# A change to a kernel

A Trainium2 kernel in raw Bass. Each change is traced through the code before it is run; then its result is given, and at the end why.

## The inputs

From the reference program:

~~~python
kernel_name = 'mk_adj_preln_d2_adj_r2_4ba3f4'
_drawn_inputs = setup_inputs
def setup_inputs(seed: int=0):
    np.random.seed(seed)
    _w = jnp.asarray
    def _rec_inputs():
        import jax
        import jax.numpy as jnp
        _gk = jax.random.key(seed)
        x = -0.0005207 + 1.001 * jax.random.normal(jax.random.fold_in(_gk, 1), (4096, 128), jnp.float32)
        _a = jax.random.bernoulli(jax.random.fold_in(_gk, 2), 0.000488281, (4096, 4096))
        adj = _a.astype(jnp.int32)
        return (x, adj)
    x, adj = _rec_inputs()
    def _L0_gnn_setup():
        import jax, jax.numpy as jnp
        import numpy as np
        N, IN_DIM, OUT_DIM = (4096, 128, 128)
        NEG_INF = -1000000000.0
        key = jax.random.key(seed)
        k1, k2, k3, k4 = jax.random.split(key, 4)
        X = jax.random.normal(k1, (N, IN_DIM), dtype=jnp.float32)
        A = jax.random.randint(k2, (N, N), 0, 2).astype(jnp.int32)
        W_fc = jax.random.normal(k3, (IN_DIM, OUT_DIM), dtype=jnp.float32) * (1.0 / np.sqrt(IN_DIM))
        b_fc = jnp.zeros((OUT_DIM,), dtype=jnp.float32)
        w_att = jax.random.normal(k4, (2 * OUT_DIM,), dtype=jnp.float32) * (1.0 / np.sqrt(2 * OUT_DIM))
        b_att = jnp.zeros((), dtype=jnp.float32)
        return {'X': X, 'A': A, 'W_fc': W_fc, 'b_fc': b_fc, 'w_att': w_att, 'b_att': b_att}
    _L0_gnn_all = _L0_gnn_setup()
    _L0_gnn_in = {k: v for k, v in _L0_gnn_all.items() if k in ('W_fc', 'b_fc', 'w_att', 'b_att')}
    del _L0_gnn_all
    def _L1_gnn_setup():
        import jax, jax.numpy as jnp
        import numpy as np
        NUM_HEADS = 4
        ALPHA = 0.2
        NEG_INF = -9000000000000000.0
        LN_EPS = 1e-05
        key = jax.random.key(seed)
        k_x, k_adj, k_W, k_a, k_g, k_b = jax.random.split(key, 6)
        N, Fin, Fout = (2048, 128, 128)
        head_dim = Fout // NUM_HEADS
        x = jax.random.normal(k_x, (N, Fin), dtype=jnp.float32)
        adj = jax.random.randint(k_adj, (N, N), 0, 2, dtype=jnp.int32)
        lim_W = 1.414 * np.sqrt(6.0 / (Fin + Fout))
        W = jax.random.uniform(k_W, (Fin, Fout), jnp.float32, -lim_W, lim_W)
        lim_a = 1.414 * np.sqrt(6.0 / (2 * head_dim + 1))
        a = jax.random.uniform(k_a, (2 * head_dim, 1), jnp.float32, -lim_a, lim_a)
        gamma = jax.random.normal(k_g, (Fout,), dtype=jnp.float32) * 0.1 + 1.0
        beta = jax.random.normal(k_b, (Fout,), dtype=jnp.float32) * 0.1
        return {'x': x, 'adj': adj, 'W': W, 'a': a, 'gamma': gamma, 'beta': beta}
    _L1_gnn_all = _L1_gnn_setup()
    _L1_gnn_in = {k: v for k, v in _L1_gnn_all.items() if k in ('W', 'a', 'gamma', 'beta')}
    del _L1_gnn_all
    return {'x': x, 'adj': adj, 'L0_gnn_W_fc': _L0_gnn_in['W_fc'], 'L0_gnn_b_fc': _L0_gnn_in['b_fc'], 'L0_gnn_w_att': _L0_gnn_in['w_att'], 'L0_gnn_b_att': _L0_gnn_in['b_att'], 'L1_gnn_W': _L1_gnn_in['W'], 'L1_gnn_a': _L1_gnn_in['a'], 'L1_gnn_gamma': _L1_gnn_in['gamma'], 'L1_gnn_beta': _L1_gnn_in['beta']}
def setup_inputs(seed=0):
    import zlib
    import numpy as np
    out = dict(_drawn_inputs(seed))
    spreads = {'L0_gnn_b_fc': (0.0, 0.1)}
    factors = {}
    for name, (base, spread) in spreads.items():
        noise = np.random.default_rng([zlib.crc32(name.encode()), seed]).standard_normal(out[name].shape)
        drawn = base * np.exp(spread * noise) if base else spread * noise
        out[name] = jnp.asarray(drawn.astype(out[name].dtype))
    for name, factor in factors.items():
        out[name] = (out[name] * factor).astype(out[name].dtype)
    return out
~~~

## The kernel

This version passes the check below. Parts that the changes do not touch are left out, as marked.

~~~python
import concourse.bass as bass
from concourse import mybir
from contextlib import ExitStack
def gnn_two_layers(nc, x, adj, w_fc, b_fc, w_att, b_att, w1, a1, gamma, beta, out):
    f32 = mybir.dt.float32
    bf16 = mybir.dt.bfloat16
    f16 = mybir.dt.float16
    f8 = mybir.dt.float8e4
    i32 = mybir.dt.int32
    u32 = mybir.dt.uint32
    u16 = mybir.dt.uint16
    i8 = mybir.dt.int8
# ... lines 13 to 15 left out
    AX = mybir.AxisListType.X
    N, D = x.shape
    P = 128
    NB = N // P
    NT = NB // 2
    HEADS = 4
    DH = D // HEADS
    C0 = D + 1
    W0 = 3 * C0 + 1
    C1 = DH + 1
    W1 = 3 * C1
    E0, E1 = D + 2, D + 2 * HEADS
    HALF = N // 2
# ... lines 29 to 32 left out
    BANK = 512
# ... lines 34 to 36 left out
    x1_dram = nc.dram_tensor("x1_rows", (P, NT, 2 * D), f32, kind="Internal").ap()
    si_dram = nc.dram_tensor("si_rows", (HEADS * NB, P), f32, kind="Internal").ap()
    ctx = ExitStack()
    with ctx:
        def sb(name, shape, dt):
            return ctx.enter_context(nc.sbuf_tensor(name, shape, dt))
        def sem(name):
            return ctx.enter_context(nc.semaphore(name))
# ... lines 45 to 61 left out
        hx = sb("hx", [P, NB, E1], f32)
        arena_a = sb("arena_a", [P, 40960], u8)
        stage = [part(arena_a, q * 8192, [HALF], i32) for q in range(4)]
        mask = [part(arena_a, 32768 + q * 2048, [HALF], u8) for q in range(2)]
# ... lines 66 to 75 left out
        v0_parts = v0[:, :, 0:3 * C0].rearrange("p j (c s) -> p j c s", s=3)
        xin = part(arena_b, 0, [NB, D], f32)
# ... lines 78 to 81 left out
        raw0 = part(arena_b, 18432, [NB, 6], f32)
# ... lines 83 to 90 left out
        xb = part(arena_c, 0, [2, 2, D], f32)
        tmp = part(arena_c, 0, [GB, C1], f32)
        arena_d = sb("arena_d", [P, 2 * E0 * 4], u8)
        wx0 = part(arena_d, 0, [E0], f32)
        bias0 = part(arena_d, E0 * 4, [E0], f32)
        ac = part(arena_d, 0, [HEADS, 2, NB], f32)
        ident = sb("ident", [P, P], f32)
        ident_h = sb("ident_h", [P, P], f16)
        ones = sb("ones", [P, P], f32)
        wx1 = sb("wx1", [P, E1], f32)
        hsum0 = sb("hsum0", [P, D], f32)
# ... lines 102 to 104 left out
        agg = sb("agg", [P, 2, C0], f32)
        cent = sb("cent", [P, 2, D], f32)
        hT = sb("hT", [P, 2, D], f32)
        stats = sb("stats", [P, 2, 6], f32)
        mv = sb("mv", [P, NB, 2], f32)
        std = sb("std", [P, NB], f32)
        rstd = sb("rstd", [P, NB], f32)
        bd = sb("bd", [P, HEADS, NB, 2], f32)
        nsj = sb("nsj", [P, HEADS, NB], f32)
        lone = sb("lone", [P, NB], f32)
        fac = sb("fac", [P, NB], f32)
        wj = sb("wj", [P, NB], f32)
        small = sb("small", [P, 16], f32)
        eps = sb("eps", [P, 1], f32)
        max_neg = sb("max_neg", [P, 1], f32)
# ... lines 120 to 125 stand in the diff
        siT = hT[:, 1, :]
        den = hT[:, 1, :].rearrange("p (h b) -> p h b", b=NB)
        si_flat = agg[:, :, :].rearrange("p k c -> p (k c)")[:, 0:HEADS * NB]
        ps = ctx.enter_context(nc.psum_tensor("ps", [P, 8 * BANK], f32))
        ps_words = [ps[:, k * BANK:(k + 1) * BANK].bitcast(f16) for k in range(2)]
        ps_l0 = [[ps[:, (2 + 2 * u + k) * BANK:(2 + 2 * u + k) * BANK + W0] for k in range(2)]
                 for u in range(2)]
        ps_l0_pair = [ps[:, (2 + 2 * u) * BANK:(4 + 2 * u) * BANK].rearrange("p (k c) -> p k c", k=2)
# ... lines 134 to 139 stand in the diff
        w_in = sem("w_in")
        wa1_zero = sem("wa1_zero")
        zeros = sem("zeros")
        consts = sem("consts")
        adj_in = [sem(f"adj_in{q}") for q in range(4)]
        xb_in = [sem(f"xb_in{u}") for u in range(2)]
        x1_stored = [sem(f"x1_stored{u}") for u in range(2)]
        stats_made = sem("stats_made")
# ... lines 148 to 155 left out
        h0_made = sem("h0_made")
        hsum_done = sem("hsum_done")
        hsum_read = sem("hsum_read")
# ... lines 159 to 165 left out
        wj_made = sem("wj_made")
        one_made = sem("one_made")
# ... lines 168 to 173 stand in the diff
        l0_done = sem("l0_done")
        l0_read = sem("l0_read")
        epi = sem("epi")
        x1_made = sem("x1_made")
        mv_made = sem("mv_made")
        std_made = sem("std_made")
        rstd_made = sem("rstd_made")
        cent_made = sem("cent_made")
        cent_T = sem("cent_T")
        hT_made = sem("hT_made")
        proj_done = sem("proj_done")
        h1_made = sem("h1_made")
# ... lines 186 to 195 left out
        hsum1_done = sem("hsum1_done")
# ... lines 197 to 202 left out
        pv_done = sem("pv_done")
# ... lines 204 to 211 left out
        o_stats = sem("o_stats")
# ... lines 213 to 220 left out
        o_made = sem("o_made")
        o_out = [sem(f"o_out{k}") for k in range(2)]
# ... lines 223 to 228 stand in the diff
        OG = 4
# ... lines 230 to 235 stand in the diff
        o_raw = part(arena_a, 8704, [NB, 6], f32)
        def flat(ap):
            return ap.rearrange("p a c -> p (a c)")
        def row(t3, b, cols=None):
            v = t3[:, bass.ds(b, 1), :] if cols is None else t3[:, bass.ds(b, 1), cols]
            return flat(v)
        def wait_value(eng, signal, value):
            eng.wait_ge(signal, value).then_inc(waits_passed, 1)
        def mean_variance(dve, raw, done):
# ... lines 245 to 248 left out
            nc.vector.tensor_tensor(mv[:, :, 1], raw[:, :, 2], raw[:, :, 5], ALU.add).then_inc(done, 1)
            dve.wait_ge(done, 3)
            nc.vector.tensor_scalar(mv[:, :, 0], total, 0.5, None, ALU.mult).then_inc(done, 1)
            nc.vector.tensor_tensor(gap2, gap, gap, ALU.mult).then_inc(done, 1)
            nc.vector.tensor_scalar(mv[:, :, 1], mv[:, :, 1], 1.0 / D, None, ALU.mult).then_inc(done, 1)
            dve.wait_ge(done, 6)
            nc.vector.scalar_tensor_tensor(out=mv[:, :, 1], in0=gap2, scalar=0.25, in1=mv[:, :, 1],
                                           op0=ALU.mult, op1=ALU.add).then_inc(done, 1)
        block = ctx.enter_context(nc.Block())
# ... lines 258 to 288 stand in the diff
            si_v = si_dram.rearrange("(h g b) m -> h g (b m)", h=HEADS, g=2)
            def rows(h, g):
                sp.dma_start(srow[g], si_v[h, g].partition_broadcast(P)).then_inc(srow_in[g], 16)
            rows(0, 0)
            rows(0, 1)
            with sp.Fori(1, HEADS) as h:
                for g in range(2):
                    wait_value(sp, cmp_act, h * (2 * NU) + (g + 1 - 2) * NU)
# ... lines 297 to 316 left out
        def _(pool):
            nc.gpsimd.memset(wa1, 0.0).then_inc(wa1_zero, 1)
            nc.gpsimd.memset(ident[:, :], 0.0).then_inc(zeros, 1)
            nc.gpsimd.memset(ident_h[:, :], 0.0).then_inc(zeros, 1)
            nc.gpsimd.memset(ones[:, :], 1.0).then_inc(consts, 1)
            nc.gpsimd.memset(eps[:, :], EPS).then_inc(consts, 1)
            nc.gpsimd.memset(hsum1[:, :, DH:C1], float(N)).then_inc(head_out, 2)
            pool.wait_ge(zeros, 2)
# ... lines 325 to 330 stand in the diff
                prod = prod_pool.rearrange("p j b c -> p (j b) c")
                base = h * (NCH * V1_LINKS) + c * V1_LINKS
                def link(ins, k):
                    ins.then_inc(v1_chain, 1)
                    wait_value(pool, v1_chain, base + k)
                if not isinstance(h, int) or c > 0:
                    wait_value(pool, v1_made, h * NCH + c)
                bd_h = bd[:, bass.ds(h, 1), js, :].rearrange("p a j b -> p (a j) b")
                nc.gpsimd.tensor_copy(prod_pool[:, :, :, DH], bd_h)
                for b in range(2):
                    last = nc.gpsimd.tensor_tensor(prod_pool[:, :, b, 0:DH], hx[:, js, bass.ds(h * DH, DH)],
# ... lines 342 to 352 left out
                def link(ins, k):
                    ins.then_inc(fin_chain, 1)
                    wait_value(pool, fin_chain, (h * 2 + g) * FIN + k)
# ... lines 356 to 388 left out
        def _(act):
# ... lines 390 to 401 left out
                    act.dma_start(wa1[h * DH:(h + 1) * DH, k * HEADS + h:k * HEADS + h + 1],
                                  a1[k * DH:(k + 1) * DH, :]).then_inc(w_in, 16)
# ... lines 404 to 424 stand in the diff
                        adj_word[:, (q % 2) * (NT // 2):(q % 2 + 1) * (NT // 2),
# ... lines 426 to 456 stand in the diff
            for k, t_k in enumerate((t_b, t_c)):
                nc.scalar.activation(ac[:, :, k, :], t_k, ACT.Exp).then_inc(exps_made, 1)
            act.wait_ge(si_T, 1)
            nc.scalar.activation(siT, ps[:, 2 * BANK:2 * BANK + P], ACT.Copy).then_inc(siT_made, 1)
            with act.Fori(0, HEADS) as h:
                for g in range(2):
                    wait_value(act, srow_in[g], h * 16 + 16)
                    with act.Fori(0, NU // 2) as jj:
                        for k in range(2):
                            act.wait_ge(q_made, h * (2 * NU) + g * NU + jj * 2 + k + 1)
                            for p in range(k + 1):
                                last = nc.scalar.activation(
# ... lines 469 to 474 left out
            for n in range(NOG):
# ... lines 476 to 478 left out
                for b in range(OG):
                    B = n * OG + b
                    last = nc.scalar.activation(o_y_buf[k][:, b, :], hx[:, B, 0:D], ACT.Identity,
                                                scale=rstd[:, B:B + 1], bias=o_bias[:, B:B + 1])
                last.then_inc(o_norm, 1)
# ... lines 484 to 491 stand in the diff
            dve.wait_ge(consts, 4)
            nc.vector.tensor_scalar(bcol_wide, ones[:, :], bcol, None, ALU.mult).then_inc(bcol_made, 1)
            dve.wait_ge(w_T, 1)
            nc.vector.tensor_copy(wt, ps_t).then_inc(wt_made, 1)
            dve.wait_ge(wx_done, 1)
            at = 7 * BANK
            nc.vector.tensor_copy(wx0[:, D:E0], ps[:, at:at + 2])
            nc.vector.tensor_copy(wx1[:, D:E1], ps[:, at + 2:at + 2 + 2 * HEADS])
            nc.vector.tensor_copy(bias0[:, :], ps[:, at + 16:at + 16 + E0]).then_inc(wx_made, 1)
            dve.wait_ge(std0_made, 1)
            nc.vector.reciprocal(rstd[:, :], std[:, :]).then_inc(rstd0_made, 1)
            dve.wait_ge(rstd0_made, 1)
            dve.wait_ge(wx_made, 1)
            def center(t):
                for k in range(2):
                    last = nc.vector.tensor_scalar(row(xin, t * 2 + k), row(xin, t * 2 + k),
# ... lines 508 to 525 stand in the diff
            dve.wait_ge(max_row, 1)
            nc.vector.reduce_max(small[0:1, 2:3], ps[0:1, 6 * BANK:6 * BANK + P], AX).then_inc(max_one, 1)
            dve.wait_ge(max_all, 1)
            nc.vector.tensor_scalar(max_neg[:, :], ps[:, 7 * BANK:7 * BANK + 1], -1.0, None, ALU.mult)\
# ... lines 530 to 532 left out
            nc.vector.tensor_scalar(std[:, :], fac[:, :], max_neg[:, :], None, ALU.subtract)\
                .then_inc(fac_steps, 1)
            dve.wait_ge(fac_steps, 2)
# ... lines 536 to 634 stand in the diff
            nc.vector.reduce_max(max4[:, :], sj, AX).then_inc(tr_max, 1)
            nc.vector.tensor_copy(si_flat.rearrange("p (h j) -> p h j", j=NB), si).then_inc(si_flat_made, 1)
            nc.vector.tensor_scalar(nsj[:, :, :], sj, -1.0, None, ALU.mult).then_inc(q_made, 2)
            dve.wait_ge(q_made, 2)
            dve.wait_ge(tr_pe, 1)
            nc.vector.reduce_max(small[0:HEADS, 0:1], ps[0:HEADS, 6 * BANK:6 * BANK + P], AX)\
# ... lines 641 to 663 left out
            with dve.Fori(0, HEADS) as h:
                for g in range(2):
# ... lines 666 to 684 left out
                    for n in range(BANKS):
# ... lines 686 to 689 left out
                        nc.vector.tensor_reduce(
                            res[g][:, 2 * n:2 * n + 2].rearrange("p a b c -> p (a b c)"),
                            ps_acc[:, n, 0:4 * W1].rearrange("p (c s) -> p c s", s=3), AX, ALU.add)\
                            .then_inc(bank_read, 1)
            dve.wait_ge(head_out, 2 * HEADS + 2)
            nc.vector.reciprocal(den, den).then_inc(o_rden, 1)
            dve.wait_ge(o_rden, 1)
            for h in range(HEADS):
                cols = hx[:, :, h * DH:(h + 1) * DH]
                last = nc.vector.tensor_tensor(cols, cols, den[:, h, :].unsqueeze(2)
# ... lines 700 to 707 stand in the diff
            nc.vector.reciprocal(rstd[:, :], std[:, :]).then_inc(o_rstd, 1)
            dve.wait_ge(o_rstd, 1)
            nc.vector.scalar_tensor_tensor(out=o_bias, in0=mv[:, :, 0], scalar=-1.0, in1=rstd[:, :],
                                           op0=ALU.mult, op1=ALU.mult).then_inc(o_bias_made, 1)
# ... lines 712 to 721 left out
        def _(pe):
            pe.wait_ge(w_in, 16 * (8 + 2 * HEADS))
            pe.wait_ge(consts, 4)
            for k, w in enumerate((wx0, wx1)):
                last = nc.tensor.transpose(ps_t[:, k, :], w[:, 0:D], ident[:, :])
            last.then_inc(w_T, 1)
            pe.wait_ge(wt_made, 1)
            pe.wait_ge(bcol_made, 1)
            at = 7 * BANK
            for o, n, lhsT, rhs in ((0, 2, wt[:, 0, :], wa0), (2, 2 * HEADS, wt[:, 1, :], wa1),
# ... lines 732 to 772 stand in the diff
                    pe.wait_ge(packed, n + 1)
                    if n >= 2:
                        pe.wait_ge(adj_kept, n - 1)
                    for a in range(NT // 2):
                        last = nc.tensor.transpose(ps_words[hf][:, a * P:(a + 1) * P],
                                                   words[hf][:, a * P:(a + 1) * P], ident_h[:, :])
                    last.then_inc(transposed, 1)
            def aggregate(B):
                s = B // 2
                pe.wait_ge(adj_kept, 2 * B + 2)
# ... lines 783 to 810 stand in the diff
                             start=True, stop=True).then_inc(tr_pe, 1)
            pe.wait_ge(si_flat_made, 1)
            nc.tensor.transpose(ps[:, 2 * BANK:2 * BANK + P], si_flat, ident[:, :]).then_inc(si_T, 1)
# ... lines 814 to 823 stand in the diff
                    for jt in range(NU):
                        k = jt % 2
                        if g == 0 and jt % (CH // 2) == 0:
                            wait_value(pe, v1_made, h * NCH + jt // (CH // 2) + 1)
# ... lines 828 to 871 left out
~~~

## The check

Each version is built for the chip and then run in the instruction-level simulator with its race detector on. The run must end, and the outputs must be finite and agree with the reference within bounds. A version can fail by a data race, a semaphore race, a deadlock, NaN or inf, wrong values, a read of memory that it has not written, or a refusal by the build. The simulator fills memory that was never written with NaN and refuses most reads of bytes that still belong to an earlier tile.

## Change 1, to the kernel above

~~~diff
--- before.py
+++ after.py
@@ -120,6 +120,7 @@
         max4 = sb("max4", [P, HEADS], f32)
         diag4 = sb("diag4", [HEADS, HEADS], f32)
         batt = sb("batt", [P, 1], f32)
+        colsum = bd[:, :, :, :].rearrange("p h j k -> p (h j k)")[:, 0:D]
         t_a = cent[:, 0, :].rearrange("p (h b) -> p h b", b=NB)
         t_b = cent[:, 1, :].rearrange("p (h b) -> p h b", b=NB)
         t_c = hT[:, 0, :].rearrange("p (h b) -> p h b", b=NB)
@@ -134,6 +135,9 @@
                       for u in range(2)]
         ps_t = ps[:, 6 * BANK:6 * BANK + 2 * D].rearrange("p (k c) -> p k c", k=2)
         ps_p = ps[:, 7 * BANK:7 * BANK + 2 * E1].rearrange("p (k c) -> p k c", k=2)
+        ps_t2 = [ps_t, ps[:, 4 * BANK:4 * BANK + 2 * D].rearrange("p (k c) -> p k c", k=2)]
+        ps_p2 = [ps_p, ps[:, 5 * BANK:5 * BANK + 2 * E1].rearrange("p (k c) -> p k c", k=2)]
+        hT2 = [hT[:, :, :], cent[:, :, :]]
         ps_acc = ps[:, :].rearrange("p (b c) -> p b c", c=BANK)
         waits_passed = sem("waits_passed")
         x_in = sem("x_in")
@@ -168,6 +172,9 @@
         v0_rest = sem("v0_rest")
         v0_cast = sem("v0_cast")
         masked = sem("masked")
+        masked_pool = sem("masked_pool")
+        colsum_steps = sem("colsum_steps")
+        v0_scaled = sem("v0_scaled")
         packed = sem("packed")
         transposed = sem("transposed")
         adj_kept = sem("adj_kept")
@@ -223,6 +230,8 @@
         NU = NT
         BANKS = 8
         EPI = 7
+        POOL_Q = (0,)
+        DVE_Q = tuple(q for q in range(4) if q not in POOL_Q)
         V1_LINKS = 6
         CH = 4
         NCH = NB // CH
@@ -230,6 +239,8 @@
         NOG = NB // OG
         V0_STEPS = [(c, s) for k in range(NCH + 2) for s in range(3) for c in [k - s] if 0 <= c < NCH]
         V0_COUNT = {cs: n + 1 for n, cs in enumerate(V0_STEPS)}
+        V0_RESTS = [cs for cs in V0_STEPS if cs[1] > 0]
+        V0_REST_COUNT = {cs: n + 1 for n, cs in enumerate(V0_RESTS)}
         o_x1_buf = [part(arena_a, k * 2048, [OG, D], f32) for k in range(2)]
         o_y_buf = [part(arena_a, 4096 + k * 2048, [OG, D], f32) for k in range(2)]
         o_bias = part(arena_a, 8192, [NB], f32)
@@ -258,31 +269,38 @@
         @block.sync
         def _(sp):
             sp.dma_start(xin.rearrange("p (t q) d -> p t (q d)", q=2), x_v).then_inc(x_in, 16)
-            def body(t, u, has0, has1, has2, half):
-                if has0:
-                    for q in range(4):
+            def masks_read(t, q):
+                if q in POOL_Q:
+                    sp.wait_ge(masked_pool, t * len(POOL_Q) + POOL_Q.index(q) + 1 - len(POOL_Q))
+                else:
+                    at = DVE_Q.index(q)
+                    sp.wait_ge(masked, t * len(DVE_Q) + at + 1 - len(DVE_Q))
+            def body(t, u, has0, has1, has3, half):
+                v = 1 - u
+                for q in range(4):
+                    if has0:
                         if not isinstance(t, int) or t > 0:
-                            sp.wait_ge(masked, t * 4 + q - 3)
+                            masks_read(t, q)
                         sp.dma_start(stage[q], adj_v[t, q // 2][:, (q % 2) * HALF:(q % 2 + 1) * HALF])\
                           .then_inc(adj_in[q], 16)
+                    if q == 1 and has3:
+                        sp.wait_ge(x1_made, t - 2)
+                        sp.dma_start(x1_dram[:, t - 3], flat(xb[:, v])).then_inc(x1_stored[v], 16)
                 if has1:
-                    v = 1 - u
-                    if not isinstance(t, int) or t > 2:
+                    if has3:
                         wait_value(sp, x1_stored[v], (half if u else half - 1) * 16)
                         sp.wait_ge(cent_made, t + NT - 2)
                     sp.dma_start(flat(xb[:, v]), x_v[:, t - 1]).then_inc(xb_in[v], 16)
-                if has2:
-                    sp.wait_ge(x1_made, t - 1)
-                    sp.dma_start(x1_dram[:, t - 2], flat(xb[:, u])).then_inc(x1_stored[u], 16)
             body(0, 0, True, False, False, 0)
             body(1, 1, True, True, False, 0)
-            body(2, 0, True, True, True, 1)
+            body(2, 0, True, True, False, 1)
             body(3, 1, True, True, True, 1)
             with sp.Fori(2, NT // 2) as half:
                 body(half * 2, 0, True, True, True, half)
                 body(half * 2 + 1, 1, True, True, True, half)
             body(NT, 0, False, True, True, NT // 2)
             body(NT + 1, 1, False, False, True, NT // 2)
+            body(NT + 2, 0, False, False, True, NT // 2 + 1)
             sp.wait_ge(siT_made, 1)
             sp.dma_start(si_dram, siT).then_inc(si_out, 16)
             sp.wait_ge(si_out, 16)
@@ -325,6 +343,45 @@
             for m in (ident, ident_h):
                 nc.gpsimd.affine_select(out=m[:, :], in_=m[:, :], compare_op=ALU.not_equal, fill=1.0,
                                         base=0, pattern=[[-1, P]], channel_multiplier=1).then_inc(consts, 1)
+            def add_to_colsum(B, k):
+                nc.gpsimd.tensor_tensor(colsum[:, :], colsum[:, :], row(hx, B, slice(0, D)), ALU.add)\
+                    .then_inc(colsum_steps, 1)
+                wait_value(pool, colsum_steps, k)
+            def compare(t):
+                for n, q in enumerate(POOL_Q):
+                    if not isinstance(t, int) or 4 * t + q >= 2:
+                        wait_value(pool, packed, t * 4 + q - 1)
+                    wait_value(pool, adj_in[q], t * 16 + 16)
+                    nc.gpsimd.tensor_scalar(mask[q % 2], stage[q], 1.0, 0.0, ALU.min, ALU.max)\
+                        .then_inc(masked_pool, 1)
+            compare(0)
+            nc.gpsimd.memset(colsum[:, :], 0.0).then_inc(colsum_steps, 1)
+            pool.wait_ge(colsum_steps, 1)
+            for t in range(NT):
+                pool.wait_ge(h0_made, t + 1)
+                for k in range(2):
+                    add_to_colsum(2 * t + k, 2 * t + k + 2)
+            pool.wait_ge(one_made, 2)
+            pool.wait_ge(wj_made, 1)
+            for c in range(NCH):
+                js = slice(c * CH, (c + 1) * CH)
+                nc.gpsimd.tensor_tensor(hx[:, js, 0:C0], hx[:, js, 0:C0],
+                                        wj[:, js].unsqueeze(2).to_broadcast([P, CH, C0]), ALU.mult)\
+                    .then_inc(v0_scaled, 1)
+            pool.wait_ge(hsum_done, 1)
+            nc.gpsimd.memset(colsum[:, :], 0.0).then_inc(colsum_steps, 1)
+            pool.wait_ge(colsum_steps, NB + 2)
+            def sums(s):
+                wait_value(pool, h1_made, s * 2 + 2)
+                for k in range(2):
+                    add_to_colsum(s * 2 + k, s * 2 + (k + NB + 3))
+            for t in range(1, 4):
+                compare(t)
+            with pool.Fori(4, NT) as t:
+                compare(t)
+                sums(t - 4)
+            for t in range(NT, NT + 4):
+                sums(t - 4)
             def build(h, c):
                 js = slice(c * CH, (c + 1) * CH)
                 dst = v1[:, js].rearrange("p j b (c s) -> p (j b) c s", s=3)
@@ -404,21 +461,28 @@
             act.wait_ge(aggr_made, 7)
             act.wait_ge(consts, 4)
             nc.scalar.activation(std[:, :], mv[:, :, 1], ACT.Sqrt, bias=eps[:, :]).then_inc(std0_made, 1)
-            act.wait_ge(cent_T, 1)
-            nc.scalar.activation(hT[:, :, :], ps_t, ACT.Copy).then_inc(hT_made, 1)
-            with act.Fori(1, NT) as t:
+            def copy_turned(t, u, free):
                 act.wait_ge(cent_T, t + 1)
-                act.wait_ge(proj_done, t)
-                nc.scalar.activation(hT[:, :, :], ps_t, ACT.Copy).then_inc(hT_made, 1)
+                if free:
+                    act.wait_ge(proj_done, t - 1)
+                nc.scalar.activation(hT2[u], ps_t2[u], ACT.Copy).then_inc(hT_made, 1)
+            copy_turned(0, 0, False)
+            copy_turned(1, 1, False)
+            with act.Fori(1, NT // 2) as tt:
+                copy_turned(tt * 2, 0, True)
+                copy_turned(tt * 2 + 1, 1, True)
             act.wait_ge(neg_made, 1)
             nc.scalar.activation(wj[:, :], hx[:, :, D + 1], ACT.Exp, bias=max_neg[:, :]).then_inc(wj_made, 1)
             act.wait_ge(fac_made, 1)
             nc.scalar.activation(fac[:, :], fac[:, :], ACT.Exp).then_inc(wj_made, 1)
             for c, s in V0_STEPS:
                 js = slice(c * CH, (c + 1) * CH)
-                act.wait_ge(v0_rest, V0_COUNT[c, s])
+                if s == 0:
+                    act.wait_ge(v0_scaled, c + 1)
+                else:
+                    act.wait_ge(v0_rest, V0_REST_COUNT[c, s])
                 nc.scalar.activation(v0_parts[:, js, :, s], hx[:, js, 0:C0], ACT.Copy).then_inc(v0_cast, 1)
-            def body(t, has0, has1, has2):
+            def body(t, u, has0, has3):
                 def keep(q):
                     act.wait_ge(transposed, t * 4 + q + 1)
                     nc.scalar.activation(
@@ -426,31 +490,37 @@
                                  bass.ds(t * (2 * P) + (q // 2) * P, P)],
                         ps_words[q % 2].rearrange("p (a m) -> p a m", m=P), ACT.Copy,
                         scale=float(ONE)).then_inc(adj_kept, 1)
+                v = 1 - u
+                if has3:
+                    act.wait_ge(mv_made, t - 2)
+                    nc.scalar.activation(std[:, 0:2], mv[:, 0:2, 1], ACT.Sqrt, bias=eps[:, :])\
+                        .then_inc(std_made, 1)
                 if has0:
                     keep(0)
                     keep(1)
-                if has2:
-                    act.wait_ge(cent_T, t + NT - 1)
+                if has3:
+                    act.wait_ge(cent_T, t + (NT - 2))
                     nc.scalar.activation(hT[:, :, :], ps_t, ACT.Copy).then_inc(hT_made, 1)
-                    act.wait_ge(proj_done, t + NT - 1)
-                    act.wait_ge(rstd_made, t - 1)
-                    for k in range(2):
-                        nc.scalar.activation(row(hx, t * 2 - 4 + k), ps_p[:, k, :], ACT.Copy,
-                                             scale=rstd[:, k:k + 1]).then_inc(h1_made, 1)
                 if has0:
                     keep(2)
                     keep(3)
-                if has1:
-                    act.wait_ge(mv_made, t)
-                    nc.scalar.activation(std[:, 0:2], mv[:, 0:2, 1], ACT.Sqrt, bias=eps[:, :])\
-                        .then_inc(std_made, 1)
-            body(0, True, False, False)
-            body(1, True, True, False)
-            with act.Fori(2, NT) as t:
-                body(t, True, True, True)
-            body(NT, False, True, True)
-            body(NT + 1, False, False, True)
+                if has3:
+                    act.wait_ge(proj_done, t + (NT - 2))
+                    act.wait_ge(rstd_made, t - 2)
+                    for k in range(2):
+                        nc.scalar.activation(row(hx, t * 2 + (k - 6)), ps_p[:, k, :], ACT.Copy,
+                                             scale=rstd[:, 2 * v + k:2 * v + k + 1]).then_inc(h1_made, 1)
+            body(0, 0, True, False)
+            body(1, 1, True, False)
+            body(2, 0, True, False)
+            body(3, 1, True, True)
+            with act.Fori(2, NT // 2) as half:
+                body(half * 2, 0, True, True)
+                body(half * 2 + 1, 1, True, True)
+            for t in range(NT, NT + 3):
+                body(t, t % 2, False, True)
             act.wait_ge(bexp_in, 1)
+            act.wait_ge(hsum1_done, 1)
             for k, slope in enumerate((1.0, SLOPE)):
                 nc.scalar.activation(bd[:, :, :, k], t_a, ACT.Exp, scale=slope).then_inc(exps_made, 1)
             act.wait_ge(aexp_in, 2)
@@ -484,8 +554,8 @@
         @block.vector
         def _(dve):
             dve.wait_ge(x_in, 16)
-            with dve.Fori(0, NB) as b:
-                nc.vector.bn_stats(row(raw0, b), row(xin, b)).then_inc(stats_made, 1)
+            for b in range(NB):
+                nc.vector.bn_stats(raw0[:, b, :], xin[:, b, :]).then_inc(stats_made, 1)
             dve.wait_ge(stats_made, NB)
             mean_variance(dve, raw0, aggr_made)
             dve.wait_ge(w_in, 16 * (8 + 2 * HEADS))
@@ -508,18 +578,21 @@
                                                    row(mv, t * 2 + k, slice(0, 1)), 0.0,
                                                    ALU.subtract, ALU.max)
                 last.then_inc(cent_made, 1)
-            def scaled(t):
+            def scaled(t, u):
                 dve.wait_ge(proj_done, t + 1)
                 for k in range(2):
                     last = nc.vector.scalar_tensor_tensor(
-                        out=row(hx, t * 2 + k, slice(0, E0)), in0=ps_p[:, k, 0:E0],
+                        out=row(hx, t * 2 + k, slice(0, E0)), in0=ps_p2[u][:, k, 0:E0],
                         scalar=rstd[:, bass.ds(t * 2 + k, 1)], in1=bias0[:, :], op0=ALU.mult, op1=ALU.add)
                 last.then_inc(h0_made, 1)
-            center(0)
-            with dve.Fori(1, NT) as t:
+            for t in range(4):
                 center(t)
-                scaled(t - 1)
-            scaled(NT - 1)
+            with dve.Fori(2, NT // 2) as tt:
+                for u in range(2):
+                    center(tt * 2 + u)
+                    scaled(tt * 2 + (u - 4), u)
+            for t in range(NT - 4, NT):
+                scaled(t, t % 2)
             dve.wait_ge(h0_made, NT)
             nc.vector.reduce_max(small[:, 0:1], hx[:, :, D + 1], AX).then_inc(max_part, 1)
             nc.vector.tensor_scalar(fac[:, :], hx[:, :, D], batt[:, :], None, ALU.add).then_inc(fac_steps, 1)
@@ -536,99 +609,141 @@
             nc.vector.scalar_tensor_tensor(out=fac[:, :], in0=fac[:, :], scalar=max_neg[:, :],
                                            in1=std[:, :], op0=ALU.subtract, op1=ALU.subtract)\
                 .then_inc(fac_made, 1)
-            dve.wait_ge(hsum_done, 1)
-            nc.vector.tensor_copy(hsum0[:, :], ps[:, 5 * BANK:5 * BANK + D]).then_inc(hsum_read, 1)
             nc.vector.memset(hx[:, :, D:C0], 1.0).then_inc(one_made, 1)
             nc.vector.memset(v0[:, :, W0 - 1:W0], 1.0).then_inc(one_made, 1)
-            dve.wait_ge(one_made, 2)
-            dve.wait_ge(wj_made, 1)
-            for c, s in V0_STEPS:
+            dve.wait_ge(hsum_done, 1)
+            nc.vector.tensor_copy(hsum0[:, :], ps[:, 3 * BANK:3 * BANK + D]).then_inc(hsum_read, 1)
+            for c, s in V0_RESTS:
                 js = slice(c * CH, (c + 1) * CH)
-                if s == 0:
-                    nc.vector.tensor_tensor(hx[:, js, 0:C0], hx[:, js, 0:C0],
-                                            wj[:, js].unsqueeze(2).to_broadcast([P, CH, C0]), ALU.mult)\
-                        .then_inc(v0_rest, 1)
-                else:
-                    dve.wait_ge(v0_cast, V0_COUNT[c, s - 1])
-                    nc.vector.tensor_tensor(hx[:, js, 0:C0], hx[:, js, 0:C0], v0_parts[:, js, :, s - 1],
-                                            ALU.subtract).then_inc(v0_rest, 1)
+                dve.wait_ge(v0_cast, V0_COUNT[c, s - 1])
+                nc.vector.tensor_tensor(hx[:, js, 0:C0], hx[:, js, 0:C0], v0_parts[:, js, :, s - 1],
+                                        ALU.subtract).then_inc(v0_rest, 1)
             dve.wait_ge(wj_made, 2)
-            def take(t):
+            def take(t, u, has0, has2, has3, half):
+                s, v = t - 2, 1 - u
                 def compare(q):
+                    if not has0:
+                        return
                     if not isinstance(t, int) or 4 * t + q >= 2:
                         dve.wait_ge(packed, t * 4 + q - 1)
                     dve.wait_ge(adj_in[q], t * 16 + 16)
                     nc.vector.tensor_scalar(mask[q % 2], stage[q], 0.0, None, ALU.is_gt).then_inc(masked, 1)
                 def pack(q):
-                    dve.wait_ge(masked, t * 4 + q + 1)
+                    if not has0:
+                        return
+                    if q in POOL_Q:
+                        dve.wait_ge(masked_pool, t * len(POOL_Q) + POOL_Q.index(q) + 1)
+                    else:
+                        dve.wait_ge(masked, t * len(DVE_Q) + DVE_Q.index(q) + 1)
                     if not isinstance(t, int) or 4 * t + q >= 2:
                         dve.wait_ge(transposed, t * 4 + q - 1)
                     pair = mask[q % 2].rearrange("p (w b) -> p w b", b=2)
                     nc.vector.scalar_tensor_tensor(out=words[q % 2], in0=pair[:, :, 1], scalar=256.0,
                                                    in1=pair[:, :, 0], op0=ALU.mult, op1=ALU.add)\
                         .then_inc(packed, 1)
-                for q in (0, 2):
-                    compare(q)
-                    compare(q + 1)
-                    pack(q)
-                    pack(q + 1)
-            def epilogue(s, v, half):
-                def link(ins, k):
-                    ins.then_inc(epi, 1)
-                    dve.wait_ge(epi, s * EPI + k)
-                later = not isinstance(s, int) or s > 0
-                two = bass.ds(s * 2, 2)
-                dve.wait_ge(l0_done, s * 2 + 2)
-                link(nc.vector.tensor_reduce(
-                    agg[:, :, :], ps_l0_pair[v][:, :, 0:3 * C0].rearrange("p k (c s) -> p k c s", s=3),
-                    AX, ALU.add), 1)
-                nc.vector.tensor_scalar(lone[:, two], ps_l0_pair[v][:, :, W0 - 1], 0.0, None, ALU.is_equal)\
-                    .then_inc(l0_read, 1)
-                link(nc.vector.tensor_tensor(small[:, 0:2], agg[:, :, D], fac[:, two], ALU.mult), 2)
-                dve.wait_ge(l0_read, s + 1)
-                link(nc.vector.scalar_tensor_tensor(out=small[:, 2:4], in0=lone[:, two], scalar=float(N),
-                                                    in1=small[:, 0:2], op0=ALU.mult, op1=ALU.add), 3)
-                link(nc.vector.reciprocal(small[:, 4:6], small[:, 2:4]), 4)
-                nc.vector.tensor_tensor(small[:, 6:8], fac[:, two], small[:, 4:6], ALU.mult)
-                link(nc.vector.tensor_tensor(small[:, 8:10], lone[:, two], small[:, 4:6], ALU.mult), 5)
-                dve.wait_ge(xb_in[v], half * 16 + 16)
-                for k in range(2):
-                    last = nc.vector.scalar_tensor_tensor(
-                        out=xb[:, v, k, :], in0=agg[:, k, 0:D], scalar=small[:, 6 + k:7 + k],
-                        in1=xb[:, v, k, :], op0=ALU.mult, op1=ALU.add)
-                link(last, 6)
-                for k in range(2):
-                    last = nc.vector.scalar_tensor_tensor(
-                        out=xb[:, v, k, :], in0=hsum0[:, :], scalar=small[:, 8 + k:9 + k],
-                        in1=xb[:, v, k, :], op0=ALU.mult, op1=ALU.add)
-                last.then_inc(x1_made, 1)
-                dve.wait_ge(x1_made, s + 1)
-                for k in range(2):
-                    last = nc.vector.bn_stats(stats[:, k, :], xb[:, v, k, :])
-                last.then_inc(epi, 1)
-                wait_value(dve, epi, s * EPI + 7)
-                for k in range(2):
-                    last = nc.vector.bn_aggr(mv[:, k, :], stats[:, k, :])
-                last.then_inc(mv_made, 1)
-                dve.wait_ge(std_made, s + 1)
-                if later:
-                    dve.wait_ge(h1_made, s * 2)
-                nc.vector.reciprocal(rstd[:, 0:2], std[:, 0:2]).then_inc(rstd_made, 1)
-                if later:
-                    dve.wait_ge(cent_T, s + NT)
-                for k in range(2):
-                    last = nc.vector.tensor_scalar(cent[:, k, :], xb[:, v, k, :], mv[:, k, 0:1], 0.0,
-                                                   ALU.subtract, ALU.max)
-                last.then_inc(cent_made, 1)
-            take(0)
-            take(1)
-            epilogue(0, 0, 0)
-            with dve.Fori(1, NT // 2) as half:
-                take(half * 2)
-                epilogue(half * 2 - 1, 1, half - 1)
-                take(half * 2 + 1)
-                epilogue(half * 2, 0, half)
-            epilogue(NT - 1, 1, NT // 2 - 1)
+                two = bass.ds(t * 2 - 4, 2)
+                def made(k):
+                    dve.wait_ge(epi, t * EPI + (k - 2 * EPI))
+                def step_sum():
+                    dve.wait_ge(l0_done, t * 2 - 2)
+                    nc.vector.tensor_reduce(
+                        agg[:, :, :], ps_l0_pair[u][:, :, 0:3 * C0].rearrange("p k (c s) -> p k c s", s=3),
+                        AX, ALU.add).then_inc(epi, 1)
+                    nc.vector.tensor_scalar(lone[:, two], ps_l0_pair[u][:, :, W0 - 1], 0.0, None, ALU.is_equal)\
+                        .then_inc(l0_read, 1)
+                def step_weight():
+                    made(1)
+                    nc.vector.tensor_tensor(small[:, 0:2], agg[:, :, D], fac[:, two], ALU.mult).then_inc(epi, 1)
+                def step_count():
+                    made(2)
+                    dve.wait_ge(l0_read, t - 1)
+                    nc.vector.scalar_tensor_tensor(out=small[:, 2:4], in0=lone[:, two], scalar=float(N),
+                                                   in1=small[:, 0:2], op0=ALU.mult, op1=ALU.add)\
+                        .then_inc(epi, 1)
+                def step_reciprocal():
+                    made(3)
+                    nc.vector.reciprocal(small[:, 4:6], small[:, 2:4]).then_inc(epi, 1)
+                def step_factors():
+                    made(4)
+                    nc.vector.tensor_tensor(small[:, 6:8], fac[:, two], small[:, 4:6], ALU.mult)
+                    nc.vector.tensor_tensor(small[:, 8:10], lone[:, two], small[:, 4:6], ALU.mult)\
+                        .then_inc(epi, 1)
+                def step_rows():
+                    made(5)
+                    dve.wait_ge(xb_in[u], half * 16)
+                    for k in range(2):
+                        last = nc.vector.scalar_tensor_tensor(
+                            out=xb[:, u, k, :], in0=agg[:, k, 0:D], scalar=small[:, 6 + k:7 + k],
+                            in1=xb[:, u, k, :], op0=ALU.mult, op1=ALU.add)
+                    last.then_inc(epi, 1)
+                def step_lone_rows():
+                    made(6)
+                    for k in range(2):
+                        last = nc.vector.scalar_tensor_tensor(
+                            out=xb[:, u, k, :], in0=hsum0[:, :], scalar=small[:, 8 + k:9 + k],
+                            in1=xb[:, u, k, :], op0=ALU.mult, op1=ALU.add)
+                    last.then_inc(x1_made, 1)
+                def step_statistics():
+                    dve.wait_ge(x1_made, t - 1)
+                    for k in range(2):
+                        last = nc.vector.bn_stats(stats[:, k, :], xb[:, u, k, :])
+                    last.then_inc(epi, 1)
+                    wait_value(dve, epi, t * EPI + (7 - 2 * EPI))
+                    for k in range(2):
+                        last = nc.vector.bn_aggr(mv[:, k, :], stats[:, k, :])
+                    last.then_inc(mv_made, 1)
+                def center_rstd():
+                    dve.wait_ge(std_made, t - 2)
+                    if not isinstance(t, int) or t > 4:
+                        dve.wait_ge(h1_made, t * 2 - 8)
+                    nc.vector.reciprocal(rstd[:, 2 * v:2 * v + 2], std[:, 0:2]).then_inc(rstd_made, 1)
+                def center_rows():
+                    dve.wait_ge(mv_made, t - 2)
+                    if not isinstance(t, int) or t > 3:
+                        dve.wait_ge(cent_T, t + (NT - 3))
+                    for k in range(2):
+                        last = nc.vector.tensor_scalar(cent[:, k, :], xb[:, v, k, :], mv[:, k, 0:1], 0.0,
+                                                       ALU.subtract, ALU.max)
+                    last.then_inc(cent_made, 1)
+                for q in (0, 1):
+                    if q in DVE_Q:
+                        compare(q)
+                if has3:
+                    center_rows()
+                    center_rstd()
+                pack(0)
+                if has2:
+                    step_sum()
+                pack(1)
+                if has2:
+                    step_weight()
+                    if 2 not in DVE_Q:
+                        step_count()
+                if 2 in DVE_Q:
+                    compare(2)
+                    if has2:
+                        step_count()
+                compare(3)
+                if has2:
+                    step_reciprocal()
+                    step_factors()
+                pack(2)
+                if has2:
+                    step_rows()
+                pack(3)
+                if has2:
+                    step_lone_rows()
+                    step_statistics()
+            take(0, 0, True, False, False, 0)
+            take(1, 1, True, False, False, 0)
+            take(2, 0, True, True, False, 1)
+            take(3, 1, True, True, True, 1)
+            with dve.Fori(2, NT // 2) as half:
+                take(half * 2, 0, True, True, True, half)
+                take(half * 2 + 1, 1, True, True, True, half)
+            take(NT, 0, False, True, True, NT // 2)
+            take(NT + 1, 1, False, True, True, NT // 2)
+            take(NT + 2, 0, False, False, True, NT // 2 + 1)
             dve.wait_ge(h1_made, 2 * NT)
             si = hx[:, :, D:D + HEADS].rearrange("p j h -> p h j")
             sj = hx[:, :, D + HEADS:E1].rearrange("p j h -> p h j")
@@ -700,8 +815,8 @@
                                                .to_broadcast([P, NB, DH]), ALU.mult)
             last.then_inc(o_scaled, 1)
             dve.wait_ge(o_scaled, 1)
-            with dve.Fori(0, NB) as b:
-                nc.vector.bn_stats(row(o_raw, b), row(hx, b, slice(0, D))).then_inc(o_stats, 1)
+            for b in range(NB):
+                nc.vector.bn_stats(o_raw[:, b, :], hx[:, b, 0:D]).then_inc(o_stats, 1)
             dve.wait_ge(o_stats, NB)
             mean_variance(dve, o_raw, o_aggr)
             dve.wait_ge(o_std, 1)
@@ -732,41 +847,38 @@
                                     (16, D, bcol_wide, ident[:, :]), (16 + D, 2, bcol_wide, wa0)):
                 last = nc.tensor.matmul(ps[:, at + o:at + o + n], lhsT, rhs, start=True, stop=True)
             last.then_inc(wx_done, 1)
-            def flip(t, rows_of, free):
+            def flip(t, u, rows_of, read):
                 pe.wait_ge(cent_made, t + 1)
-                if free:
-                    pe.wait_ge(hT_made, t)
+                if read > 0:
+                    pe.wait_ge(hT_made, read)
                 for k in range(2):
-                    last = nc.tensor.transpose(ps_t[:, k, :], rows_of(k), ident[:, :])
+                    last = nc.tensor.transpose(ps_t2[u][:, k, :], rows_of(k), ident[:, :])
                 last.then_inc(cent_T, 1)
-            def project(t, w, cols):
+            def project(t, u, w, cols):
                 pe.wait_ge(hT_made, t + 1)
                 for k in range(2):
-                    last = nc.tensor.matmul(ps_p[:, k, 0:cols], hT[:, k, :], w[:, 0:cols], start=True, stop=True)
+                    last = nc.tensor.matmul(ps_p2[u][:, k, 0:cols], hT2[u][:, k, :], w[:, 0:cols],
+                                            start=True, stop=True)
                 last.then_inc(proj_done, 1)
-            def column_sums(B):
-                return nc.tensor.matmul(ps[:, 5 * BANK:5 * BANK + D], ones[:, :], hx[:, B, 0:D],
-                                        start=(B == 0), stop=(B == NB - 1))
+            def column_sums(bank, done):
+                nc.tensor.matmul(ps[:, bank * BANK:bank * BANK + D], ones[:, :], colsum[:, :],
+                                 start=True, stop=True).then_inc(done, 1)
             pe.wait_ge(wx_made, 1)
-            flip(0, lambda k: xin[:, k, :], False)
-            for t in range(NT):
-                if t + 1 < NT:
-                    flip(t + 1, lambda k: xin[:, 2 * (t + 1) + k, :], True)
-                if t:
-                    pe.wait_ge(h0_made, t)
-                project(t, wx0, E0)
-                if t:
-                    column_sums(2 * t - 2)
-                    column_sums(2 * t - 1)
-            pe.wait_ge(h0_made, NT)
-            column_sums(NB - 2)
-            column_sums(NB - 1).then_inc(hsum_done, 1)
+            for t in range(NT + 1):
+                if t < NT:
+                    flip(t, t % 2, lambda k: xin[:, 2 * t + k, :], t - 1)
+                if t > 0:
+                    if t > 2:
+                        pe.wait_ge(h0_made, t - 2)
+                    project(t - 1, (t - 1) % 2, wx0, E0)
             pe.wait_ge(max_part, 1)
             nc.tensor.matmul(ps[0:1, 6 * BANK:6 * BANK + P], small[:, 0:1], ident[:, :],
                              start=True, stop=True).then_inc(max_row, 1)
             pe.wait_ge(max_one, 1)
             nc.tensor.matmul(ps[:, 7 * BANK:7 * BANK + 1], ones[0:1, :], small[0:1, 2:3],
                              start=True, stop=True).then_inc(max_all, 1)
+            pe.wait_ge(colsum_steps, NB + 1)
+            column_sums(3, hsum_done)
             def turn(B):
                 for hf in range(2):
                     n = 2 * B + hf
@@ -783,28 +895,31 @@
                 if B % 2 == 0 and s >= 2:
                     pe.wait_ge(l0_read, s - 1)
                 for J in range(NB):
+                    if B == 0 and J % CH == 0:
+                        pe.wait_ge(v0_cast, V0_COUNT[J // CH, 2])
                     last = nc.tensor.matmul(ps_l0[s % 2][B % 2], adj_f8[:, J // 2, B * P:(B + 1) * P, J % 2],
                                             v0[:, J, :], start=(J == 0), stop=(J == NB - 1))
                 last.then_inc(l0_done, 1)
-            for t in range(NT + 2):
+            for t in range(NT + 3):
+                s = t - 3
                 if t < NT:
                     turn(2 * t)
+                if s >= 0:
+                    flip(NT + s, 0, lambda k: cent[:, k, :], NT + s)
+                if 1 <= t <= NT:
+                    aggregate(2 * t - 1)
+                if t < NT:
+                    turn(2 * t + 1)
+                if s >= 0:
+                    if s >= 1:
+                        pe.wait_ge(h1_made, 2 * s)
+                    else:
+                        pe.wait_ge(h0_made, NT)
+                    project(NT + s, 0, wx1, E1)
                 if t == 0:
-                    pe.wait_ge(v0_cast, 3 * NCH)
                     pe.wait_ge(one_made, 2)
                     pe.wait_ge(hsum_read, 1)
-                if t >= 2:
-                    flip(NT + t - 2, lambda k: cent[:, k, :], True)
-                if 1 <= t <= NT:
-                    aggregate(2 * t - 1)
-                if t >= 2:
-                    if t >= 3:
-                        pe.wait_ge(h1_made, 2 * t - 4)
-                    else:
-                        pe.wait_ge(h0_made, NT)
-                    project(NT + t - 2, wx1, E1)
                 if t < NT:
-                    turn(2 * t + 1)
                     aggregate(2 * t)
             pe.wait_ge(tr_max, 1)
             nc.tensor.matmul(ps[0:HEADS, 6 * BANK:6 * BANK + P], max4[:, :], ident[:, :],
@@ -814,10 +929,10 @@
             pe.wait_ge(tr_diag, 1)
             nc.tensor.matmul(ps[:, 7 * BANK:7 * BANK + HEADS], ones[0:HEADS, :], diag4[:, :],
                              start=True, stop=True).then_inc(tr_pe, 1)
-            column_sums(0).then_inc(pv_done, 2)
-            for B in range(1, NB):
-                last = column_sums(B)
-            last.then_inc(hsum1_done, 1)
+            pe.wait_ge(colsum_steps, 2 * NB + 2)
+            nc.tensor.matmul(ps[:, 5 * BANK:5 * BANK + D], ones[:, :], colsum[:, :],
+                             start=True, stop=True).then_inc(pv_done, 2)
+            column_sums(5, hsum1_done)
             pe.wait_ge(siT_made, 1)
             with pe.Fori(0, HEADS) as h:
                 for g in range(2):
~~~

### Trace

1. Hunks, in the diff's order.
 - `colsum` is a 128-column view of `bd`. `ps_t2` adds bank 4, `ps_p2` adds bank 5, and `hT2` adds `cent`.
 - New semaphores: `masked_pool`, `colsum_steps`, `v0_scaled`. New constants: `POOL_Q`, `DVE_Q`, `V0_RESTS`, `V0_REST_COUNT`.
 - SP: stage waits are split by engine, and x1 stores move to step t-3.
 - Pool: quarter 0 masks, column sums, and scaling of `hx` by `wj`.
 - ACT: two-slot `copy_turned`, cast waits, and h1 work three steps behind.
 - DVE: unrolled bn_stats, centering four ahead, hsum from bank 3, and interleaved epilogue pieces.
 - PE: two-slot flip and project, sums from `colsum`, per-chunk `v0_cast` waits, and NT+3 trips.
 - Constants: NB=32, NT=16, NCH=8, C0=129, W0=388, E0=130, E1=136.

2. Do the first-layer slots collide?
 - `flip(t)` waits `hT_made` >= t-1, which is ACT's copy t-2, the last reader of that slot. At t=2 it waits 1; at t=15 it waits 14.
 - `project(p)` with p=t-1 waits `h0_made` >= p-1, which is `scaled(p-2)`, and `hT_made` >= p+1.
 - ACT's copy t waits `proj_done` >= t-1, which is project t-2, the last reader of `hT2[u]`.
 - DVE centers 0..3. The loop tt=2..7 centers 4..15 and scales 0..11, and the tail scales 12..15.
 - All slots are ordered. Banks 4 and 5 hold 256 and 272 floats, under 512. Two start=True writes share a bank, but nothing accumulates there.

3. Does `colsum` count correctly?
 - The memset gives 1. B=0 waits 2 and B=31 waits 33. PE waits NB+1=33 before reading.
 - Pool waits `hsum_done` before the second memset, then waits 34.
 - In the second pass B=0 waits 35 and B=31 waits 66, and PE waits 2*NB+2=66.
 - The later overwrite of `bd` by `ACT.Exp` follows `act.wait_ge(hsum1_done, 1)`, after PE's last read. `tr_diag` precedes this on PE, and the printed maxima do not need the exps, so no cycle is visible.

4. Does scaling on Pool disturb `hx`?
 - The sums read columns 0:128 before the scaling on the same queue, each with its own wait. The memset of column 128 touches none of them.
 - Pool waits `one_made` 2 and `wj_made` 1 before writing columns 0:129. ACT's exp read column 129, outside that range. DVE read column 128 for `fac` before its memset.
 - The v0 memset now precedes `hsum_done`. If v0 shares bytes with `xin`, the flips are already done, because DVE has passed proj_done 16.
 - DVE waits `hsum_done` only after both memsets, so Pool and PE are not blocked in a circle.

5. Cast pipeline: order is (0,0),(1,0),(0,1),(2,0),(1,1),(0,2).
 - ACT (0,0) waits `v0_scaled` 1. DVE (0,1) waits cast count 1, then ACT (0,1) waits rest count 1.
 - PE's B=0 waits `V0_COUNT[J // CH, 2]`: chunk 0 waits 6 and chunk 7 waits 24, which is all of them.
 - `hsum_read` and `one_made` stay ahead of `aggregate(0)`. DVE's own read of `hsum0` is ordered through PE and `l0_done`.

6. Masks.
 - Pool compare(t) waits `packed` >= 4t-1, the pack of quarter 2 at t-1, the last reader of mask[0]. DVE quarter 2 waits 4t+1, after quarter 0 is packed. Quarters 1 and 3 wait 4t and 4t+2.
 - Pack 0 waits `masked_pool` t+1. Packs 1, 2 and 3 wait `masked` 3t+1, 3t+2 and 3t+3.
 - SP reloads stage[0] at `masked_pool` >= t, and the others at 3t-2, 3t-1 and 3t. These equal the reads of trip t-1.
 - min 1 then max 0 on values 0 and 1 gives 0 and 1. Operands are SBUF only, so Pool may take them.
 - Pool now writes mask[0] early. Stage, mask and two 2 KiB word buffers would fill 40960 bytes. Other aliases stand in lines left out.

7. xb and x1.
 - take(2) uses xb[0] at `xb_in[0]` >= 16, loaded in body(1).
 - Body(3) stores row 0 after `x1_made` >= 1. It waits `x1_stored[0]` 16 and `cent_made` 17, then loads x_2; take(4) waits 32.
 - Middle, t=8, half=4: store 5 from xb[1], wait `x1_stored[1]` >= 48 (stores 1, 3, 5) and `cent_made` >= 22 (step 5), load x_7.
 - Tail: body(16) loads x_15, body(18) stores row 15, and take(17) waits 128, eight loads.

8. Epilogue counts.
 - Seven `epi` increments per step: sum, weight, count, reciprocal, factors, rows, statistics. `made(k)` waits 7(t-2)+k.
 - The `lone` operation no longer waits for the reduce, yet PE waits only `l0_read`. The Trainium skill's PSUM page states that the VectorE queue is strict FIFO, and the kernel already marks pairs by their last instruction, as in `last.then_inc(h0_made, 1)`. Neither instruction reads the other's output.
 - `step_count` waits `l0_read` t-1 for `lone`.

9. std, mv, rstd, cent.
 - ACT rewrites std at body(t) after waiting `rstd_made` t-3 in body(t-1), which is its last reader.
 - DVE rewrites mv in take(t) after `std_made` t-2, so ACT has read it.
 - rstd has two slots. take(5) rewrites slot 0 after `h1_made` 2, and take(t) after 2t-8, the values of step t-5.
 - `cent` is rewritten after `cent_T` NT+t-3, the flip of step t-4. At t=3 its use as hT2[1] ended before `proj_done` 16, already waited by DVE.

10. Second-layer PE, trip t with s=t-3.
 - Flip waits `hT_made` NT+s, the copy of s-1, and project waits `h1_made` 2s.
 - ACT rewrites hT after having waited for project s-1 in the previous body. At t=3, `cent_T` 17 follows project 15 on PE.
 - aggregate(2t) waits `l0_read` t-1, which take(t) gives. Bank 3 is free through `hsum_read`. Banks 4 and 5 were last read by ACT's copy 15 and scaled(15), both ahead of `max_part`.

11. Is there a cycle in one trip?
 - ACT's sqrt at t needs the end of take(t-1). That needs `l0_done` 2t-4 from PE trip t-2, and packs fed by keeps of body(t-2) and earlier.
 - take(t)'s `std_made` wait needs ACT to finish body(t-1), which needs project(t-4) in PE trip t-1. From DVE that needs only take(t-1) and earlier.
 - PE turn(2t) needs `adj_kept` 4t. turn(2t+1) needs 4t+1 and 4t+2, which are keep(0) and keep(1), issued before ACT's `cent_T` wait. The flip precedes turn(2t+1), and ACT copies hT before keep(2).
 - Pool's sums(t-4) need `h1_made` from body(t-1), after compare(t) is issued. SP's store wait needs only take(t-1). No cycle closes.

12. End: PE's s reaches 15 at t=18, `l0_done` reaches 32, and ACT bodies reach 18. `h1_made` reaches 32, as DVE and Pool expect. The bank 5 product is issued twice, once with `pv_done` +2 as before and once for `hsum1_done`. Both hold the complete sum.

13. Weighing: no printed line opens a fault. The riskiest new access is Pool's in-place sum in the bytes of `bd`. It is closed by `pool.wait_ge(hsum_done, 1)` and `act.wait_ge(hsum1_done, 1)`. Residual risk is in unseen aliases and unseen waits. The forecast is a pass.

Verdict before the run: it passes the check (chance of passing: 85 in 100).

### Result

The version passed the check.

## Why change 1 passed

A near version failed with a data race:

~~~text
RaceCondition: Single-core race (core 0)
READ(mv) without proper synchronization with prior op WRITE(mv) which is DVE instruction #169, but this READ is only synchronized with DVE instructions through #168.
Prior Instruction I-1964 : DVE BNStatsAggregate out=[dt.float32@mv_set:[[64, 128], [1, 2]]] in=[dt.float32@stats_set:[[12, 128], [1, 6]]] 
[cut]
~~~

From that version to this one:

~~~diff
--- before.py
+++ after.py
@@ -699,4 +699,5 @@
                     nc.vector.reciprocal(rstd[:, 2 * v:2 * v + 2], std[:, 0:2]).then_inc(rstd_made, 1)
                 def center_rows():
+                    dve.wait_ge(mv_made, t - 2)
                     if not isinstance(t, int) or t > 3:
                         dve.wait_ge(cent_T, t + (NT - 3))
~~~

The tightest place is `center_rows` on DVE. The change moves the centring of step t-3 into take(t). It also places `center_rows()` ahead of `center_rstd()`, so the `std_made` wait comes after the first read of `mv[:, k, 0:1]`.

Before the change, `dve.wait_ge(std_made, s + 1)` stood ahead of the centring. ACT raised it only after its own `mv_made` wait, so it ordered `bn_aggr` before the read indirectly.

Now `dve.wait_ge(mv_made, t - 2)` does this directly. At t=3 it waits for 1, the increment of step 0; at t=8 it waits for 6, that of step 5. The second `bn_aggr` carries the increment.

The near version differs only by lacking that line. Its message names a READ of `mv` against the WRITE by DVE #169, a `BNStatsAggregate`, with ordering only through #168. The printed text is cut before the reader. The one added wait stands directly ahead of the centring `tensor_scalar`, and ACT's read of `mv` has its own `mv_made` wait, so the reader is that `tensor_scalar`.

The rule comes from the message and a skill page: program order on VectorE does not make a read after a write safe. The Trainium skill's VectorE page reports stale reads on trn2 when a `[P,1]` statistic is the next instruction's scalar operand without a semaphore. Whether this pair, with `compare(1)` between them in most trips, would go stale on a chip is not run.

The trace in hindsight. No step decided the case at its tightest point. Step 9 came nearest: it treats `mv` as rewritten "after `std_made` t-2, so ACT has read it". That closes the overwrite against ACT's read but not DVE's own read after `bn_aggr`, and `mv_made` in `center_rows` is never quoted. The verdict was right with that closure missing.

Recounts that hold: `colsum_steps` 33, 34, 35 and 66; `h1_made` 2 at take(5); `cent_made` 22 and `x1_stored[1]` 48 at t=8.

Step 4's "If v0 shares bytes" and step 6's "would fill 40960 bytes" rest on left-out lines. The pass settles those aliases and the cycle doubt of step 11, for the simulator.

To carry over. When a pipelined rewrite moves a consumer ahead of a cross-engine wait on the same queue, check whether that wait also ordered a same-engine write before the consumer's read. If it did, find the wait or explicit drain that now does so.
